# A change to a kernel

A Trainium2 kernel in Tile for eight cores. Each change is traced through the code before it is run; then its result is given, and at the end why.

## The inputs

From the reference program:

~~~python
kernel_name = 'mk_conv_preact_d2_conv_nhwc192_r2_d35baf'
~~~

The reference program's inputs, by name, type and shape, before any split over the cores:

~~~text
x: bfloat16 [2, 128, 128, 96]
L0_conv_w_qkv: bfloat16 [1, 1, 96, 288]
L0_conv_b_qkv: bfloat16 [288]
L0_conv_w_dw: bfloat16 [3, 3, 1, 288]
L0_conv_b_dw: bfloat16 [288]
L0_conv_temperature: bfloat16 [1, 4, 1, 1]
L0_conv_w_out: bfloat16 [1, 1, 96, 96]
L0_conv_b_out: bfloat16 [96]
~~~

## The kernel

This version passes the check below.

~~~python
import contextlib
import numpy as np
import concourse.bass as bass
from concourse import mybir
from concourse.libnrt import PhysicalAddress, get_dma_mask_from_physical, logical_to_physical_core_id
ET = mybir.EngineType
ALU = mybir.AluOpType
ACTF = mybir.ActivationFunctionType
AX = mybir.AxisListType
BF = mybir.dt.bfloat16
F16 = mybir.dt.float16
F32 = mybir.dt.float32
I32 = mybir.dt.int32
G8 = [list(range(8))]
MAGIC = 192.0
BIG = 1.0e30
def input_shard_spec():
    return {}
def _np_bf(a):
    import ml_dtypes
    return np.ascontiguousarray(a).astype(ml_dtypes.bfloat16)
def _consts():
    c = {}
    tab = np.zeros((8, 128, 8), np.float32)
    for r in range(8):
        tab[r, :, 0] = float(r % 4 != 0)
        tab[r, :, 1] = float(r % 4 != 3)
        tab[r, :, 2] = float(r >= 4)
        tab[r, :, 3] = -float(r % 4 == 0)
        tab[r, :, 4] = -float(r % 4 == 3)
        tab[r, :, 5] = -1.0
        tab[r, 0, 5] = -float(r % 4 == 0)
        tab[r, 33, 5] = -float(r % 4 == 3)
    c["tab"] = tab
    idf = np.eye(128, dtype=np.float32)
    ch = np.arange(96)
    g3 = (ch[:, None] // 3 == ch[None, :] // 3).astype(np.float32) / 49152.0
    hmask = np.where(ch[:, None] // 24 == ch[None, :] // 24, 0.0, -BIG).astype(np.float32)
    blk = np.zeros((128, 128), np.float32)
    for t in range(4):
        blk[32 * t:32 * t + 24, 32 * t:32 * t + 32] = 0.5
    big = np.full((128, 3, 24, 3), -BIG, np.float32)
    wgt = np.zeros((128, 3, 24, 3), np.float32)
    dlt = np.zeros((128, 24, 3), np.float32)
    sel = np.zeros((128, 4, 8, 3, 3), np.float32)
    for t in range(4):
        for a in range(24):
            h, ki = divmod(a, 3)
            p = 32 * t + a
            dlt[p, a, :] = 1.0
            sel[p, t, h, ki, :] = 1.0
            for kj in range(3):
                f = h * 9 + ki * 3 + kj
                for b in range(24):
                    h2, ki2 = divmod(b, 3)
                    for kj2 in range(3):
                        f2 = h2 * 9 + ki2 * 3 + kj2
                        wgt[p, 2 - kj, b, kj2] = (8 - f2 % 8) * 16384 + ((t * 8 + h2) * 3 + ki2) * 96 + kj2
                        if f // 8 == f2 // 8 and f != f2:
                            big[p, 2 - kj, b, kj2] = 0.0
    c["cf1"] = np.concatenate([idf, np.pad(g3, ((0, 32), (0, 0))), np.pad(hmask, ((0, 32), (0, 0)))], axis=1)
    c["cf"] = np.concatenate([
        blk, big.reshape(128, -1), wgt.reshape(128, -1), dlt.reshape(128, -1)], axis=1)
    cw = np.array([min(i, 2, 127 - i) + 1 for i in range(128)], np.float32)
    cc = np.array([min(i, 2, 95 - i) + 1 for i in range(96)], np.float32)
    sh = np.zeros((128, 3, 128), np.float32)
    for ki in range(3):
        for i in range(126):
            sh[i, ki, i + ki] = 1.0
    row = np.zeros((128, 128 + 384), np.float32)
    row[0, :128] = -MAGIC * cw
    row[0, 128:] = np.tile(cc, 4)
    c["cb1"] = _np_bf(idf)
    c["cb"] = _np_bf(np.concatenate([sh.reshape(128, -1), sel.reshape(128, -1), row], axis=1))
    c["cnt"] = np.ascontiguousarray(cw[:, None] * cc[None, :])
    hm = np.zeros((4, 96), np.float32)
    for i in range(96):
        hm[i // 24, i] = 1.0
    c["hm"] = hm
    c["one"] = _np_bf(np.ones((1, 4096), np.float32))
    return c
def _runs(j):
    res = []
    f, end = 8 * j, 8 * j + 8
    while f < end:
        u, kj = divmod(f, 3)
        if kj == 0 and end - f >= 3:
            n = (end - f) // 3
            res.append((u, n, 0, 3, f - 8 * j))
            f += 3 * n
        else:
            n = min(3 - kj, end - f)
            res.append((u, 1, kj, n, f - 8 * j))
            f += n
    return res
def kernel(tc, ins, outs):
    nc = tc.nc
    C = _consts()
    cd = {k: nc.inline_tensor(v, name="cst_" + k) for k, v in C.items()}
    x = ins["x"].rearrange("b h w c -> (b h) w c")
    of = outs[0].rearrange("b h w c -> (b h) w c")
    w_qkv = ins["L0_conv_w_qkv"].rearrange("a b c o -> (a b c) o")
    b_qkv = ins["L0_conv_b_qkv"].rearrange("(a o) -> a o", a=1)
    w_dw = ins["L0_conv_w_dw"].rearrange("a b c o -> c (a b o)")
    b_dw = ins["L0_conv_b_dw"].rearrange("(a o) -> a o", a=1)
    temp = ins["L0_conv_temperature"].rearrange("a h b c -> h (a b c)")
    w_out = ins["L0_conv_w_out"].rearrange("a b c o -> (a b c) o")
    b_out = ins["L0_conv_b_out"].rearrange("(a o) -> a o", a=1)
    pid = nc.sync.partition_id()
    pida = nc.scalar.partition_id()
    pidv = nc.vector.partition_id()
    v = nc.vector
    act = nc.scalar
    pe = nc.tensor
    gp = nc.gpsimd
    with tc.sbuf_pool(name="sb", bufs=1) as P, tc.sbuf_pool(name="sb2", bufs=2) as P2, contextlib.ExitStack() as ctx:
        ph1 = contextlib.ExitStack()
        P1 = ph1.enter_context(tc.sbuf_pool(name="sb1", bufs=1))
        man = contextlib.ExitStack()
        man.enter_context(tc.manual_schedule(engines={ET.PE, ET.DVE, ET.Activation, ET.SP}))
        xs = P.tile([128, 35, 97], BF, name="xs")
        s1 = P1.tile([128, 34, 97], BF, name="s1")
        s2 = P1.tile([128, 34, 97], BF, name="s2")
        cb1 = P.tile([128, 128], BF, name="cb1")
        cf1 = P.tile([128, 320], F32, name="cf1")
        tabt = P.tile([128, 8], F32, name="tabt")
        v.memset(xs[:, :, 96:97], 1.0)
        for q in range(4):
            nc.sync.dma_start(out=xs[:, 1 + 8 * q:9 + 8 * q, 0:96],
                              in_=x[bass.ds(pid * 32 + 8 * q, 8), :, :].rearrange("h w c -> w h c"))
        act.dma_start(out=cb1[:], in_=cd["cb1"][:, :])
        act.dma_start(out=xs[:, 33:35, 0:96], in_=x[bass.ds((pida * 32 + 32) % 256, 2), :, :].rearrange("h w c -> w h c"))
        act.dma_start(out=tabt[:], in_=cd["tab"][bass.ds(pida, 1), :, :].rearrange("a p f -> (a p) f"))
        act.dma_start(out=xs[:, 0:1, 0:96], in_=x[bass.ds((pida * 32 + 255) % 256, 1), :, :].rearrange("h w c -> w h c"))
        wq = P.tile([97, 288], BF, name="wq")
        dwb = P1.tile([97, 9, 288], BF, name="dwb")
        mh = P.tile([128, 2], F32, name="mh")
        gp.memset(mh[:], -0.5)
        sb1 = P.tile([97, 2], F32, name="sb1")
        gp.memset(sb1[:], 1.0)
        onesb = P.tile([128, 128], BF, name="onesb")
        gp.memset(onesb[:], 1.0)
        xT = P1.tile([97, 36, 130], BF, name="xT")
        gp.memset(xT[:, 0:1, :], 0.0)
        gp.memset(xT[:, 35:36, :], 0.0)
        gp.memset(xT[:, :, 0:1], 0.0)
        gp.memset(xT[:, :, 129:130], 0.0)
        ones = P.tile([128, 128], F32, name="ones")
        gp.memset(ones[:], 1.0)
        x1b = P.tile([128, 32, 97], BF, name="x1b")
        gp.memset(x1b[:, :, 96:97], 1.0)
        gp.dma_start(out=cf1[:], in_=cd["cf1"][:, :])
        gp.dma_start(out=wq[0:96, :], in_=w_qkv)
        gp.dma_start(out=wq[96:97, :], in_=b_qkv)
        bdw = P.tile([97, 288], BF, name="bdw")
        gp.dma_start(out=bdw[96:97, :], in_=b_dw)
        mt = P.tile([97, 96], BF, name="mt")
        gp.dma_start(out=mt[96:97, :], in_=b_out)
        wo = P.tile([96, 96], BF, name="wo")
        gp.dma_start(out=wo[:], in_=w_out)
        tmp4 = P.tile([4, 1], BF, name="tmp4")
        gp.dma_start(out=tmp4[:], in_=temp)
        hm = P.tile([4, 96], F32, name="hm")
        gp.dma_start(out=hm[:], in_=cd["hm"][:, :])
        idb = cb1[:]
        idf = cf1[:, 0:128]
        g3 = cf1[0:96, 128:224]
        hmask = cf1[0:96, 224:320]
        tmf = P.tile([4, 1], F32, name="tmf")
        gp.tensor_copy(tmf[:], tmp4[:])
        vS = P1.tile([97, 32, 128], BF, name="vS")
        for q in range(4):
            lo, hi = 8 * q, (8 * q + 8 if q < 3 else 34)
            if q == 3:
                v.tensor_scalar(xs[:, 33:35, :], xs[:, 33:35, :], tabt[:, 1:2], None, ALU.mult)
                v.tensor_scalar(xs[:, 0:1, :], xs[:, 0:1, :], tabt[:, 0:1], None, ALU.mult)
            nc.sync.dma_start(out=s1[0:127, lo:hi, :], in_=xs[1:128, 1 + lo:1 + hi, :])
        for q in range(4):
            lo, hi = 8 * q, (8 * q + 8 if q < 3 else 34)
            nc.sync.dma_start(out=s2[0:126, lo:hi, :], in_=xs[2:128, 1 + lo:1 + hi, :])
        cb = P.tile([128, C["cb"].shape[1]], BF, name="cb")
        cnt = P.tile([128, 96], F32, name="cnt")
        cf = P.tile([128, C["cf"].shape[1]], F32, name="cf")
        idh = P.tile([128, 128], F16, name="idh")
        gp.tensor_copy(idh[:], cb1[:])
        o = 0
        sh = cb[:, o:o + 384].rearrange("p (a b) -> p a b", a=3); o += 384
        sel = cb[:, o:o + 288].rearrange("p (a b) -> p a b", b=3); o += 288
        cwr = cb[0:1, o:o + 128]; o += 128
        ccr = cb[0:1, o:o + 384]; o += 384
        o = 0
        blk = cf[:, o:o + 128]; o += 128
        bigm = cf[:, o:o + 216].rearrange("p (a b c) -> p a b c", a=3, b=24); o += 216
        wgt = cf[:, o:o + 216].rearrange("p (a b c) -> p a b c", a=3, b=24); o += 216
        dlt = cf[:, o:o + 72].rearrange("p (b c) -> p b c", b=24); o += 72
        W9 = P1.tile([97, 9, 288], BF, name="W9")
        Wp = P1.tile([97, 9, 288], BF, name="Wp")
        W9f = W9[:].rearrange("p a b -> p (a b)")
        Wpf = Wp[:].rearrange("p a b -> p (a b)")
        def stats_payload(ptile, name):
            pay = P.tile([96, 2], F32, name=name)
            junk = P.tile([96, 96], F32, name=name + "j")
            act.copy(pay[:, 0:1], ptile[0:96, 96:97])
            v.scalar_tensor_tensor(junk[:], ptile[0:96, 0:96], 1.0, idf[0:96, 0:96], ALU.mult, ALU.mult, accum_out=pay[:, 1:2])
            return pay
        def exchange(pay, n, name):
            gat = P.tile([96, 8, n], F32, name=name)
            with tc.collective(replica_groups=G8, shared_outs=[gat[:]], sems=1) as cc:
                inc = cc.remote_dma_broadcast_einops(gat[:], pay[:], remote_sem=cc.sems[0], repeat="R p f -> S p R f")
                cc.wait_inc(cc.sems[0], inc, acquire=[gat[:]])
            return gat
        def total(gat, n, name):
            tot = P.tile([96, n], F32, name=name + "t")
            v.tensor_reduce(tot[:], gat[:, bass.ds((pidv // 4) * 4, 4), :].rearrange("p r f -> p f r"), axis=AX.X, op=ALU.add)
            return tot
        def rstd_mean(ps, name, out):
            mv = P.tile([96, 2], F32, name=name + "mv")
            v.tensor_copy(mv[:], ps)
            msq = P.tile([96, 1], F32, name=name + "q")
            v.tensor_tensor(msq[:], mv[:, 0:1], mv[:, 0:1], ALU.mult)
            v.scalar_tensor_tensor(msq[:], mv[:, 1:2], 1e-5, msq[:], ALU.add, ALU.subtract)
            gp.tensor_tensor(out[:, 0:1], msq[:], mh[0:96, 0:1], ALU.pow)
            return mv
        HD = [(0, 0), (1, 0), (2, 0), (0, 1), (1, 1), (2, 1), (1, -1), (2, -1), (0, 2), (1, 2), (2, 2), (1, -2), (2, -2)]
        Ab = P1.tile([97, 13, 97], BF, name="Ab")
        with tc.psum_pool(name="ps_m", bufs=1) as PM:
            with tc.psum_pool(name="ps_a", bufs=1) as PA:
                st1 = PA.tile([97, 97], F32, name="st1")
                A0 = PA.tile([97, 2, 97], F32, name="A0")
                A1 = PA.tile([97, 3, 97], F32, name="A1")
                A2 = PA.tile([97, 3, 97], F32, name="A2")
                Am1 = PA.tile([97, 2, 97], F32, name="Am1")
                Am2 = PA.tile([97, 2, 97], F32, name="Am2")
                Dm = P.tile([97, 97], BF, name="Dm")
                nm_ = [0]
                def mtile():
                    nm_[0] += 1
                    return PM.tile([128, 512], F32, name=f"m{nm_[0] % 2}")
                def mA(which, h):
                    f, l = h == 0, h == 31
                    if which == 0:
                        pe.matmul(A0[:], xs[:, 1 + h, :], xs[:, 2 + h:4 + h, :], start=f, stop=l)
                    elif which == 1:
                        pe.matmul(A1[:], xs[0:127, 1 + h, :], s1[0:127, h:h + 3, :], start=f, stop=l)
                    elif which == 2:
                        pe.matmul(A2[:], xs[0:126, 1 + h, :], s2[0:126, h:h + 3, :], start=f, stop=l)
                    elif which == 3:
                        pe.matmul(Am1[:], s1[0:127, h, :], xs[0:127, 2 + h:4 + h, :], start=f, stop=l)
                    else:
                        pe.matmul(Am2[:], s2[0:126, h, :], xs[0:126, 2 + h:4 + h, :], start=f, stop=l)
                def tr(i):
                    n = 8 if i < 4 else 2
                    mb_ = mtile()[0:97, :].bitcast(BF).rearrange("p (a b) -> p a b", b=128)
                    for k in range(n):
                        src = 1 + 8 * i + k if i < 4 else (0, 33)[k]
                        pe.transpose(mb_[:, k, :], xs[:, src, :], idb)
                    if i == 4:
                        act.copy(xT[:, 1, 1:129], mb_[:, 0, :])
                        act.copy(xT[:, 34, 1:129], mb_[:, 1, :])
                    elif i % 2 == 0:
                        act.copy(xT[:, 2 + 8 * i:10 + 8 * i, 1:129], mb_)
                    else:
                        v.tensor_copy(xT[:, 2 + 8 * i:10 + 8 * i, 1:129], mb_)
                def wmul(i):
                    v.tensor_tensor(W9[:, 3 * i:3 * i + 3, :], dwb[:, 3 * i:3 * i + 3, :],
                                    wq[:].unsqueeze(1).broadcast_to([97, 3, 288]), ALU.mult)
                    if i == 1:
                        v.tensor_tensor(W9[96:97, 4, :], W9[96:97, 4, :], bdw[96:97, :], ALU.add)
                def gn1():
                    tot1 = total(gat1, 2, "gat1")
                    m = mtile()
                    pe.matmul(m[0:96, 0:2], g3, tot1[:], start=True, stop=True)
                    mv = rstd_mean(m[0:96, 0:2], "g1", sb1[0:96, :])
                    v.tensor_scalar(Dm[:], idf[0:97, 0:97], sb1[:, 0:1], None, ALU.mult)
                    v.scalar_tensor_tensor(Dm[0:96, 96:97], mv[:, 0:1], -1.0, sb1[0:96, 0:1], ALU.mult, ALU.mult)
                def wprime(i):
                    m = mtile()
                    pe.matmul(m[0:97, 0:432], Dm[:], W9f[:, 432 * i:432 * i + 432], start=True, stop=True)
                    if i % 2 == 0:
                        act.copy(Wpf[:, 432 * i:432 * i + 432], m[0:97, 0:432])
                    else:
                        v.tensor_copy(Wpf[:, 432 * i:432 * i + 432], m[0:97, 0:432])
                for q in range(4):
                    for h in range(8 * q, 8 * q + 8):
                        pe.matmul(st1[:], xs[:, 1 + h, :], xs[:, 1 + h, :], start=(h == 0), stop=(h == 31))
                    tr(q)
                    if q == 0:
                        act.dma_start(out=dwb[:].rearrange("p a b -> p (a b)"), in_=w_dw.broadcast_to([97, 2592]))
                pay1 = stats_payload(st1, "pay1")
                gat1 = exchange(pay1, 2, "gat1")
                act.activation(Ab[:, 0, :], st1[:], ACTF.Copy, scale=0.5)
                tr(4)
                for h in range(32):
                    mA(0, h)
                for i in range(3):
                    wmul(i)
                v.tensor_copy(Ab[:, 1:3, :], A0[:])
                for h in range(32):
                    if h == 26:
                        gn1()
                    mA(1, h)
                act.copy(Ab[:, 3:6, :], A1[:])
                for h in range(32):
                    if h >= 10 and h % 4 == 2:
                        wprime((h - 10) // 4)
                    mA(3, h)
                v.tensor_copy(Ab[:, 6:8, :], Am1[:])
                act.dma_start(out=vS[96:97, :, :].rearrange("p a b -> p (a b)"), in_=cd["one"][:, :])
                act.dma_start(out=cb[:], in_=cd["cb"][:, :])
                act.dma_start(out=cnt[:], in_=cd["cnt"][:, :])
                act.dma_start(out=cf[:], in_=cd["cf"][:, :])
                for h in range(16):
                    mA(2, h)
                ph = [mtile() for i in range(2)]
                for k in range(3):
                    pe.matmul(ph[0][:, 0:192], xT[:, 2, k:k + 128], Wp[:, 6 + k, 0:192], start=(k == 0), stop=(k == 2))
                for k in range(3):
                    pe.matmul(ph[0][:, 192:384], xT[:, 33, k:k + 128], Wp[:, k, 0:192], start=(k == 0), stop=(k == 2))
                for k in range(3):
                    pe.matmul(ph[1][0:34, 0:192], xT[:, k:k + 34, 1], Wp[:, 3 * k + 2, 0:192], start=(k == 0), stop=(k == 2))
                for k in range(3):
                    pe.matmul(ph[1][0:34, 192:384], xT[:, k:k + 34, 128], Wp[:, 3 * k, 0:192], start=(k == 0), stop=(k == 2))
                nph = P1.tile([128, 4, 192], BF, name="nph")
                rph = P1.tile([128, 4, 288], BF, name="rph")
                grp = [(ph[0], 0, 128, 3), (ph[0], 192, 128, 4), (ph[1], 0, 34, 5), (ph[1], 192, 34, 5)]
                for i, (pt, co, n, tcol) in enumerate(grp):
                    v.tensor_scalar(nph[0:n, i, :], pt[0:n, co:co + 192], tabt[0:n, tcol:tcol + 1], None, ALU.mult)
                for i in range(2):
                    n = (128, 34)[i]
                    pv = ph[i][0:n, 0:384].rearrange("p (a b) -> p a b", b=192)
                    act.copy(rph[0:n, 2 * i:2 * i + 2, 0:96], pv[:, :, 0:96])
                    act.activation(rph[0:n, 2 * i:2 * i + 2, 96:288], pv, ACTF.Copy, scale=0.5)
                for h in range(16, 32):
                    mA(2, h)
                v.tensor_copy(Ab[:, 8:11, :], A2[:])
                for h in range(32):
                    mA(4, h)
                act.copy(Ab[:, 11:13, :], Am2[:])
            with tc.psum_pool(name="ps_y", bufs=1) as PY:
                Yp = [PY.tile([97, 2, 192], F32, name=f"yp{i}") for i in range(5)]
                gk = PY.tile([96, 288], F32, name="gk")
                Y = P1.tile([97, 9, 192], BF, name="Y")
                for t9 in range(9):
                    ty, tx = divmod(t9, 3)
                    use = [(i, (ty - dy) * 3 + tx - dx) for i, (dy, dx) in enumerate(HD)
                           if 0 <= ty - dy < 3 and 0 <= tx - dx < 3]
                    for n_, (i, tp) in enumerate(use):
                        pe.matmul(Yp[t9 // 2][:, t9 % 2, :], Ab[:, i, :], Wp[:, tp, 0:192], start=(n_ == 0), stop=(n_ == len(use) - 1))
                    if t9 % 2 == 1 or t9 == 8:
                        b_ = t9 // 2
                        w_ = 2 if t9 % 2 else 1
                        if b_ % 2 == 0:
                            act.copy(Y[:, 2 * b_:2 * b_ + w_, :], Yp[b_][:, 0:w_, :])
                        else:
                            v.tensor_copy(Y[:, 2 * b_:2 * b_ + w_, :], Yp[b_][:, 0:w_, :])
                for i, (pt, co, n, tcol) in enumerate(grp):
                    pe.matmul(gk[:, 0:192].rearrange("p (a b) -> p a b", b=96), nph[0:n, i, 96:192],
                              rph[0:n, i, :].rearrange("p (a b) -> p a b", b=96)[:, 0:3:2, :], start=(i == 0), stop=False)
                for t9 in range(9):
                    pe.matmul(gk[:, 0:192], Wp[:, t9, 96:192], Y[:, t9, :], start=False, stop=False)
                    pe.matmul(gk[:, 0:96], Y[:, t9, 96:192], Wp[:, t9, 0:96], start=False, stop=(t9 == 8))
                for i, (pt, co, n, tcol) in enumerate(grp):
                    pe.matmul(gk[:, 192:288], nph[0:n, i, 0:96], rph[0:n, i, 96:192], start=(i == 0), stop=False)
                for t9 in range(9):
                    pe.matmul(gk[:, 192:288], Wp[:, t9, 0:96], Y[:, t9, 0:96], start=False, stop=(t9 == 8))
                pay2 = P.tile([96, 98], F32, name="pay2")
                junk2 = P.tile([96, 96], F32, name="junk2")
                act.copy(pay2[:, 0:96], gk[:, 0:96])
                v.scalar_tensor_tensor(junk2[:], gk[:, 96:192], 1.0, idf[0:96, 0:96], ALU.mult, ALU.mult, accum_out=pay2[:, 96:97])
                v.scalar_tensor_tensor(junk2[:], gk[:, 192:288], 1.0, idf[0:96, 0:96], ALU.mult, ALU.mult, accum_out=pay2[:, 97:98])
        gat2 = exchange(pay2, 98, "gat2")
        x1 = P.tile([128, 32, 96], F32, name="x1")
        with tc.psum_pool(name="ps_d", bufs=1) as PD, tc.psum_pool(name="ps_v", bufs=3) as PV, tc.psum_pool(name="ps_o", bufs=3) as PO:
            def vblock(b):
                pv = PV.tile([96, 512], F32, name="pv")
                for t9 in range(9):
                    ky, kx = divmod(t9, 3)
                    pe.matmul(pv[:].rearrange("p (a b) -> p a b", b=128), Wp[:, t9, 192:288],
                              xT[:, 4 * b + ky + 1:4 * b + ky + 5, kx:kx + 128], start=(t9 == 0), stop=(t9 == 8))
                act.copy(vS[0:96, 4 * b:4 * b + 4, :], pv[:].rearrange("p (a b) -> p a b", b=128))
            st2 = PD.tile([96, 97], F32, name="st2")
            def oproj(b):
                po = PO.tile([128, 4, 96], F32, name="po")
                for i in range(4):
                    pe.matmul(po[:, i, :], vS[:, 4 * b + i, :], mt[:], start=True, stop=True)
                v.tensor_tensor(x1[:, 4 * b:4 * b + 4, :], po[:], xs[:, 1 + 4 * b:5 + 4 * b, 0:96], ALU.add)
                act.copy(x1b[:, 4 * b:4 * b + 4, 0:96], x1[:, 4 * b:4 * b + 4, :])
            def ostat(b):
                for i in range(4):
                    r = 4 * b + i
                    pe.matmul(st2[:], x1b[:, r, 0:96], x1b[:, r, :], start=(r == 0), stop=(r == 31))
            tps = PD.tile([96, 96], F32, name="lp")
            pe.matmul(tps[:, 0:1], hm[:], tmf[:], start=True, stop=True)
            t96 = P.tile([96, 1], F32, name="t96")
            v.tensor_copy(t96[:], tps[:, 0:1])
            vblock(0)
            vblock(1)
            tot2 = total(gat2, 98, "gat2")
            rn = P.tile([96, 2], F32, name="rn")
            v.tensor_scalar(rn[:], tot2[:, 96:98], 2.0, 1e-24, ALU.mult, ALU.max)
            gp.tensor_tensor(rn[:], rn[:], mh[0:96, 0:2], ALU.pow)
            rqt = P.tile([96, 1], F32, name="rqt")
            v.tensor_tensor(rqt[:], rn[:, 1:2], t96[:], ALU.mult)
            dk = P.tile([96, 96], F32, name="dk")
            v.tensor_scalar(dk[:], idf[0:96, 0:96], rn[:, 0:1], None, ALU.mult)
            vblock(2)
            lp = PD.tile([96, 96], F32, name="lp")
            pe.matmul(lp[:], tot2[:, 0:96], dk[:], start=True, stop=True)
            lg = P.tile([96, 96], F32, name="lg")
            v.scalar_tensor_tensor(lg[:], lp[:], rqt[:], hmask, ALU.mult, ALU.add)
            nm = P.tile([96, 1], F32, name="nm")
            v.tensor_reduce(nm[:], lg[:], axis=AX.X, op=ALU.max, negate=True)
            ex = P.tile([96, 96], F32, name="ex")
            ssum = P.tile([96, 1], F32, name="ssum")
            act.activation(ex[:], lg[:], ACTF.Exp, bias=nm[:], scale=1.0, accum_out=ssum[:])
            sqd = P.tile([96, 1], F32, name="sqd")
            act.activation(sqd[:], ssum[:], ACTF.Sqrt)
            rs = P.tile([96, 1], F32, name="rs")
            v.reciprocal(rs[:], ssum[:])
            pr = P.tile([96, 96], BF, name="pr")
            v.tensor_scalar(pr[:], ex[:], rs[:], None, ALU.mult)
            vblock(3)
            vblock(4)
            mtp = PD.tile([96, 96], F32, name="lp")
            pe.matmul(mtp[:], pr[:], wo[:], start=True, stop=True)
            v.tensor_copy(mt[0:96, :], mtp[:])
            vblock(5)
            for b in range(3):
                oproj(b)
            vblock(6)
            for b in range(3, 6):
                oproj(b)
            for b in range(3):
                ostat(b)
            vblock(7)
            oproj(6)
            for b in range(3, 6):
                ostat(b)
            oproj(7)
            ostat(6)
            ostat(7)
            pay3 = stats_payload(st2, "pay3")
        ph1.close()
        gat3 = exchange(pay3, 2, "gat3")
        tot3 = total(gat3, 2, "gat3")
        GS = P.tile([128, 4, 8, 3, 96], F16, name="GS")
        base = P.tile([128, 32, 96], BF, name="base")
        cntb = P.tile([128, 96], F32, name="cntb")
        gp.tensor_scalar(cntb[:], cnt[:], tabt[:, 2:3], None, ALU.mult)
        GA = GS[:].rearrange("p t h k c -> p t (h k) c")
        c8 = P.tile([128, 36], F32, name="c8")
        offi = P.tile([1, 2, 20], I32, name="offi")
        PH = ctx.enter_context(tc.psum_pool(name="ps_h", bufs=1))
        bets = [PH.tile([128, 336], F32, name=f"bet{p}") for p in range(2)]
        rq_ = PH.tile([128, 2, 216], F32, name="rq")
        rqs = [rq_[:, p, :] for p in range(2)]
        for p in range(2):
            v.memset(bets[p][64 * p:64 * p + 64, :], 0.0)
        with tc.psum_pool(name="ps_f", bufs=1) as PF, tc.psum_pool(name="ps_g", bufs=3) as PG:
            mb = PF.tile([128, 2, 96], F32, name="mb")
            warm = PF.tile([96, 512], F32, name="warm")
            for k in range(2):
                tk = tot3[:, k:k + 1]
                pe.matmul(mb[:, k, :], bass.AP(tensor=tk.tensor, offset=tk.offset, ap=[list(tk.ap[0]), [0, 128]]), g3, start=True, stop=True)
            mbs = P.tile([128, 2, 96], F32, name="mbs")
            act.copy(mbs[:, 0, :], mb[:, 0, :])
            var = P.tile([128, 96], F32, name="var")
            v.tensor_tensor(var[:], mbs[:, 0, :], mb[:, 0, :], ALU.mult)
            v.scalar_tensor_tensor(var[:], mb[:, 1, :], 1e-5, var[:], ALU.add, ALU.subtract)
            act.activation(var[:], var[:], ACTF.Sqrt)
            v.reciprocal(mbs[:, 1, :], var[:])
            v.tensor_tensor(mbs[:, 0, :], mbs[:, 0, :], mbs[:, 1, :], ALU.mult)
            def gn2(e, t, h0, h1):
                n = h1 - h0
                gt = P2.tile([128, 8, 96], F32, name="gt" + "01"[e is gp])
                e.tensor_tensor(gt[:, 0:n, :], x1[:, 8 * t + h0:8 * t + h1, :], mbs[:, 1, :].unsqueeze(1).broadcast_to([128, n, 96]), ALU.mult)
                e.tensor_tensor(GS[:, t, h0:h1, 0, :], gt[:, 0:n, :], mbs[:, 0, :].unsqueeze(1).broadcast_to([128, n, 96]), ALU.subtract)
            def shift1(t):
                nc.sync.dma_start(out=GS[0:127, t, :, 1, :], in_=GS[1:128, t, :, 0, :])
            def shift(t, ki, e):
                for k in range(2):
                    pg = PG.tile([128, 4, 96], F32, name="pg")
                    pe.matmul(pg[0:126, :, :], idh[:, ki:ki + 126], GS[:, t, 4 * k:4 * k + 4, 0, :], start=True, stop=True)
                    (act.copy if e is act else v.tensor_copy)(GS[0:126, t, 4 * k:4 * k + 4, ki, :], pg[0:126, :, :])
            def gram(p, lo, hi):
                et = bets[p][:, 120:336].rearrange("p (a b c) -> p a b c", a=3, b=24)
                bt = bets[p][:, 0:120].rearrange("p (a b) -> p a b", b=5)
                if lo == 2:
                    for kj, c_, first, last in ((0, 0, 1, 0), (0, 1, 0, 1), (1, 1, 1, 0), (1, 94, 0, 1), (2, 94, 1, 0), (2, 95, 0, 1)):
                        for t in (2 * p, 2 * p + 1):
                            pe.matmul(et[32 * t:32 * t + 24, 2 - kj, :, :], GA[0:126, t, :, c_], GA[0:126, t, :, c_ - kj:c_ - kj + 3],
                                      start=bool(first), stop=bool(last), tile_position=(0, 32 * t))
                for c_ in range(lo, hi):
                    for t in (2 * p, 2 * p + 1):
                        pe.matmul(bt[32 * t:32 * t + 24, :, :], GA[0:126, t, :, c_], GA[0:126, t, :, c_ - 2:c_ + 3],
                                  start=(c_ == 2), stop=(c_ == 93), tile_position=(0, 32 * t))
            def argmin(p):
                lo, hi = 64 * p, 64 * p + 64
                q = slice(lo, hi)
                gm = P.tile([128, 3, 24, 3], F32, name=f"gm{p}")
                ets = P.tile([128, 216], F32, name=f"ets{p}")
                act.copy(ets[q], bets[p][q, 120:336])
                if p:
                    yield None
                b0 = bets[p][q, 0:120].rearrange("p (a b) -> p a b", b=5)[:, 0:24, 0:3]
                bs = bass.AP(tensor=b0.tensor, offset=b0.offset, ap=[list(b0.ap[0]), [1, 3], list(b0.ap[1]), [1, 3]])
                v.tensor_tensor(gm[q], bs, ets[q].rearrange("p (a b c) -> p a b c", a=3, b=24), ALU.add)
                dg = P.tile([128, 24, 3], F32, name=f"dg{p}")
                g0 = gm[q, 0, :, :]
                gd = bass.AP(tensor=g0.tensor, offset=g0.offset + 2 * 72, ap=[list(g0.ap[0]), [3, 24], [-71, 3]])
                v.tensor_tensor(dg[q], gd, dlt[q], ALU.mult)
                sq = rqs[p][q, 144:216]
                yield lambda: pe.matmul(sq, blk[q, lo:hi], dg[q].rearrange("p a b -> p (a b)"), start=True, stop=True)
                D = P.tile([128, 3, 72], F32, name=f"D{p}")
                v.tensor_tensor(D[q].rearrange("p a b -> p (a b)"), gm[q].rearrange("p a b c -> p (a b c)"),
                                bigm[q].rearrange("p a b c -> p (a b c)"), ALU.add)
                v.tensor_tensor(D[q], D[q], sq.unsqueeze(1).broadcast_to([64, 3, 72]), ALU.subtract)
                yield None
                mx = P.tile([128, 3], F32, name=f"mx{p}")
                v.tensor_reduce(mx[q], D[q], axis=AX.X, op=ALU.max)
                wgv = wgt.rearrange("p a b c -> p a (b c)")
                for k in range(3):
                    v.scalar_tensor_tensor(D[q, k, :], D[q, k, :], mx[q, k:k + 1], wgv[q, k, :], ALU.is_equal, ALU.mult)
                yield None
                nn = P.tile([128, 3], F32, name=f"nn{p}")
                v.tensor_reduce(nn[q], D[q], axis=AX.X, op=ALU.max)
                ns = P.tile([128, 48, 3], F32, name=f"ns{p}")
                n0 = nn[q]
                nr = bass.AP(tensor=n0.tensor, offset=n0.offset + 2, ap=[list(n0.ap[0]), [0, 48], [-1, 3]])
                v.tensor_tensor(ns[q], sel[q, 48 * p:48 * p + 48, :], nr, ALU.mult)
                rr = rqs[p][:, 0:144]
                yield lambda: pe.matmul(rr, ones[q], ns[q].rearrange("p a b -> p (a b)"), start=True, stop=True)
                rr = rr.rearrange("p (a b) -> p a b", b=8)
                um = P.tile([128, 18], F32, name=f"um{p}")
                v.tensor_reduce(um[:], rr, axis=AX.X, op=ALU.min)
                umi = P.tile([1, 18], I32, name=f"umi{p}")
                v.tensor_copy(umi[:], um[0:1, :])
                v.tensor_scalar(offi[0:1, p, 0:18], umi[:], 16383, None, ALU.bitwise_and)
                yield None
                ec = P.tile([128, 18, 8], F32, name=f"ec{p}")
                cp = c8[:, 18 * p:18 * p + 18]
                v.tensor_tensor(ec[:], rr, um[:].unsqueeze(2).broadcast_to([128, 18, 8]), ALU.is_equal)
                v.tensor_reduce(cp, ec[:], axis=AX.X, op=ALU.add)
                v.tensor_scalar(cp, cp, 0.125, None, ALU.mult)
                yield None
            gn2(gp, 1, 4, 8)
            gn2(v, 0, 0, 8)
            gn2(v, 1, 0, 4)
            gn2(gp, 3, 4, 8)
            for i in range(3):
                pe.matmul(warm[:, 0:192], mbs[:, 0, :], mbs[:].rearrange("p a b -> p (a b)"), start=True, stop=True)
            shift(0, 1, act)
            shift(0, 2, act)
            shift(1, 1, v)
            shift(1, 2, act)
            gn2(v, 2, 0, 8)
            gn2(v, 3, 0, 4)
            shift1(2)
            shift1(3)
            for t in range(4):
                bt_ = P2.tile([128, 8, 96], F32, name="bt_")
                gp.tensor_tensor(bt_[:], GS[:, t, :, 0, :], cntb[:].unsqueeze(1).broadcast_to([128, 8, 96]), ALU.mult)
                gp.tensor_tensor(base[:, 8 * t:8 * t + 8, :], bt_[:], x1[:, 8 * t:8 * t + 8, :], ALU.add)
            gram(0, 2, 94)
            am = argmin(0)
            f = next(am)
            shift(2, 2, act)
            shift(3, 2, act)
        lands = []
        chunks = []
        for t in range(4):
            for (h0, h1) in ([(0, 2), (2, 4), (4, 8)], [(0, 4), (4, 8)], [(0, 4), (4, 8)], [(0, 4), (4, 7), (7, 8)])[t]:
                chunks.append((t, h0, h1))
        lands = [nc.dram_tensor(f"land{n}", [8, h1 - h0, 128, 96], BF) for n, (t, h0, h1) in enumerate(chunks)]
        GF = GS[:].rearrange("p t h k c -> p (t h k c)")
        BIAS = MAGIC - 0.5
        mg = P.tile([128, 1], F32, name="mg")
        v.memset(mg[:], BIAS)
        with tc.sbuf_pool(name="sb3", bufs=2) as P3, tc.sbuf_pool(name="sb5", bufs=3) as P5, \
                tc.sbuf_pool(name="sb4", bufs=8) as P4, tc.psum_pool(name="ps_z", bufs=3) as PZ:
            man.close()
            man.enter_context(tc.manual_schedule(engines={ET.PE, ET.DVE, ET.Activation, ET.SP, ET.Pool}))
            cc = ctx.enter_context(tc.collective(replica_groups=G8, shared_outs=[l_[:, :, :, :] for l_ in lands], sems=len(chunks)))
            fls = {}
            regs = {}
            ON_POOL = range(1, 36, 2)
            ON_DVE = ()
            def product(t, j):
                if j == 0:
                    fls[t] = P3.tile([128, 72, 94], BF, name="fl")
                i = 9 * t + j
                p, ii = divmod(i, 18)
                if ii == 0:
                    _, regs[p] = nc.values_load_multi_w_load_instructions(
                        offi[0:1, p, 0:18], engines=(ET.DVE,), min_val=0, max_val=9216 - 94,
                        skip_runtime_bounds_check_because="each offset is one of the constants in wgt, all within the bounds")
                pr_ = P4.tile([128, 8, 94], F16, name="pr_")
                mu = GF[0:126, bass.ds(regs[p][ii], 94)]
                gu = GS[0:126, t, :, :, :].rearrange("p h k c -> p (h k) c")
                for (u, nu, kj, nkj, q) in _runs(j):
                    i0 = gu[:, u:u + nu, :]
                    oo = pr_[0:126, q:q + nu * nkj, :].rearrange("p (a b) c -> p a b c", a=nu)
                    if nu == 1:
                        ap0 = bass.AP(tensor=i0.tensor, offset=i0.offset + kj, ap=[list(i0.ap[0]), [1, nkj], [1, 94]])
                        v.tensor_tensor(oo[:, 0], ap0, mu.unsqueeze(1).broadcast_to([126, nkj, 94]), ALU.mult)
                    else:
                        ap0 = bass.AP(tensor=i0.tensor, offset=i0.offset + kj, ap=[list(i0.ap[0]), list(i0.ap[1]), [1, nkj], [1, 94]])
                        v.tensor_tensor(oo, ap0, mu.unsqueeze(1).unsqueeze(1).broadcast_to([126, nu, nkj, 94]), ALU.mult)
                if i == 0:
                    next(am0)
                dst = fls[t][0:126, 8 * j:8 * j + 8, :]
                if i in ON_POOL:
                    gp.tensor_scalar(dst, pr_[0:126, :, :], c8[0:126, i:i + 1], BIAS, ALU.mult, ALU.add)
                elif i in ON_DVE:
                    v.tensor_scalar(dst, pr_[0:126, :, :], c8[0:126, i:i + 1], BIAS, ALU.mult, ALU.add)
                else:
                    act.activation(dst, pr_[0:126, :, :], ACTF.Identity, bias=mg[0:126, :], scale=c8[0:126, i:i + 1])
                if i == 2:
                    next(am)
            def fold(n):
                t, h0, h1 = chunks[n]
                nh = h1 - h0
                flk = fls[t][:].rearrange("p (h k) c -> p h k c", k=9)
                pz = PZ.tile([128, 4, 96], F32, name="pz")
                pe.matmul(pz[:, 0:nh, :].rearrange("p a b -> p (a b)"), cwr, ccr[:, 0:96 * nh], start=True, stop=False)
                pe.matmul(pz[:, 0:nh, :].rearrange("p a b -> p (a b)"), idb, base[:, 8 * t + h0:8 * t + h1, :].rearrange("p a b -> p (a b)"), start=False, stop=False)
                for k in range(9):
                    ki, kj = divmod(k, 3)
                    pe.matmul(pz[:, 0:nh, kj:kj + 94], sh[0:126, ki, :], flk[0:126, h0:h1, k, :], start=False, stop=(k == 8))
                return pz
            def send(n, pz):
                t, h0, h1 = chunks[n]
                nh = h1 - h0
                res = P5.tile([128, 4, 96], BF, name="res")
                act.copy(res[:, 0:nh, :], pz[:, 0:nh, :])
                for arm in tc.SwitchCoreId([ET.Pool, ET.SP], n=256):
                    r = arm.logical % 8
                    b0 = arm.logical - r
                    tp = logical_to_physical_core_id(b0, arm.node_id_4)
                    pa = PhysicalAddress.from_phys(tp, node_id=arm.node_id_4)
                    masks = [get_dma_mask_from_physical(logical_to_physical_core_id(b0 + k, arm.node_id_4), tp) for k in range(8)]
                    if r:
                        dst, src = lands[n][r].rearrange("h w c -> w h c"), res[:, 0:nh, :]
                        cc.remote_dma(dst, src, remote_sem=cc.sems[n],
                                      pid=pa.pnc, routing_id=pa.rid, dma_engine_mask=masks[r])
                    else:
                        cc.wait_entry_barrier(synchronizes=[lands[n][:, :, :, :]])
                        nc.sync.dma_start(out=of[8 * t + h0:8 * t + h1].rearrange("h w c -> w h c"), in_=res[:, 0:nh, :])
                        cc.wait_inc(cc.sems[n], sum(bin(m).count("1") for m in masks[1:]), acquire=[lands[n][:, :, :, :]])
                        ov_ = of.rearrange("(k t h) w c -> t k h (w c)", t=4, h=8)
                        nc.sync.dma_start(out=ov_[t, 1:8, h0:h1], in_=lands[n][1:8].rearrange("k h w c -> k h (w c)"))
            f()
            next(am)
            next(am)
            f = next(am)
            gram(1, 2, 26)
            f()
            next(am)
            gram(1, 26, 94)
            am0, am = am, argmin(1)
            pend = []
            nxt = 0
            for i in range(36):
                t, j = divmod(i, 9)
                product(t, j)
                for q in range((7, 9, 10, 12, 14, 16).count(i)):
                    f = next(am)
                    if f:
                        f()
                if pend and pend[0][0] <= i:
                    send(*pend.pop(0)[1:])
                while nxt < len(chunks) and 8 * (i - 9 * chunks[nxt][0]) + 8 >= 9 * chunks[nxt][2]:
                    pend.append((i + (3, 3, 4, 4)[min(nxt, 3)], nxt, fold(nxt)))
                    nxt += 1
            for p_ in pend:
                send(*p_[1:])
            man.close()
~~~

## The check

Each version is built for the chip and then run in the instruction-level simulator with its race detector on. The run must end, and the outputs must be finite and agree with the reference within bounds. A version can fail by a data race, a semaphore race, a deadlock, NaN or inf, wrong values, a read of memory that it has not written, or a refusal by the build. The simulator fills memory that was never written with NaN and refuses most reads of bytes that still belong to an earlier tile. Tile gives a tile its slot at its first write; tiles of one tag take their slots in the order in which the code first writes them, while other ready work may be reordered; a deadlock over slots is found when the kernel is built.

## Change 1, to the kernel above

~~~diff
--- before.py
+++ after.py
@@ -67,17 +67,15 @@
     for ki in range(3):
         for i in range(126):
             sh[i, ki, i + ki] = 1.0
-    row = np.zeros((128, 128 + 384), np.float32)
-    row[0, :128] = -MAGIC * cw
-    row[0, 128:] = np.tile(cc, 4)
+            sh[126, ki, i + ki] = -MAGIC
     c["cb1"] = _np_bf(idf)
-    c["cb"] = _np_bf(np.concatenate([sh.reshape(128, -1), sel.reshape(128, -1), row], axis=1))
+    c["cb"] = _np_bf(np.concatenate([sh.reshape(128, -1), sel.reshape(128, -1)], axis=1))
     c["cnt"] = np.ascontiguousarray(cw[:, None] * cc[None, :])
     hm = np.zeros((4, 96), np.float32)
     for i in range(96):
         hm[i // 24, i] = 1.0
     c["hm"] = hm
-    c["one"] = _np_bf(np.ones((1, 4096), np.float32))
+    c["one"] = _np_bf(np.ones((1, 72 * 94), np.float32))
     return c
 def _runs(j):
     res = []
@@ -186,8 +184,6 @@
         o = 0
         sh = cb[:, o:o + 384].rearrange("p (a b) -> p a b", a=3); o += 384
         sel = cb[:, o:o + 288].rearrange("p (a b) -> p a b", b=3); o += 288
-        cwr = cb[0:1, o:o + 128]; o += 128
-        ccr = cb[0:1, o:o + 384]; o += 384
         o = 0
         blk = cf[:, o:o + 128]; o += 128
         bigm = cf[:, o:o + 216].rearrange("p (a b c) -> p a b c", a=3, b=24); o += 216
@@ -305,7 +301,7 @@
                         wprime((h - 10) // 4)
                     mA(3, h)
                 v.tensor_copy(Ab[:, 6:8, :], Am1[:])
-                act.dma_start(out=vS[96:97, :, :].rearrange("p a b -> p (a b)"), in_=cd["one"][:, :])
+                act.dma_start(out=vS[96:97, :, :].rearrange("p a b -> p (a b)"), in_=cd["one"][:, 0:4096])
                 act.dma_start(out=cb[:], in_=cd["cb"][:, :])
                 act.dma_start(out=cnt[:], in_=cd["cnt"][:, :])
                 act.dma_start(out=cf[:], in_=cd["cf"][:, :])
@@ -447,6 +443,9 @@
         base = P.tile([128, 32, 96], BF, name="base")
         cntb = P.tile([128, 96], F32, name="cntb")
         gp.tensor_scalar(cntb[:], cnt[:], tabt[:, 2:3], None, ALU.mult)
+        fl2 = [P.tile([128, 72, 94], BF, name=f"fl{k}") for k in range(2)]
+        for k in range(2):
+            nc.sync.dma_start(out=fl2[k][126:127, :, :].rearrange("p a b -> p (a b)"), in_=cd["one"][:, :])
         GA = GS[:].rearrange("p t h k c -> p t (h k) c")
         c8 = P.tile([128, 36], F32, name="c8")
         offi = P.tile([1, 2, 20], I32, name="offi")
@@ -576,7 +575,7 @@
         BIAS = MAGIC - 0.5
         mg = P.tile([128, 1], F32, name="mg")
         v.memset(mg[:], BIAS)
-        with tc.sbuf_pool(name="sb3", bufs=2) as P3, tc.sbuf_pool(name="sb5", bufs=3) as P5, \
+        with tc.sbuf_pool(name="sb5", bufs=3) as P5, \
                 tc.sbuf_pool(name="sb4", bufs=8) as P4, tc.psum_pool(name="ps_z", bufs=3) as PZ:
             man.close()
             man.enter_context(tc.manual_schedule(engines={ET.PE, ET.DVE, ET.Activation, ET.SP, ET.Pool}))
@@ -585,9 +584,13 @@
             regs = {}
             ON_POOL = range(1, 36, 2)
             ON_DVE = ()
+            wm = PH.tile([96, 512], F32, name="wm")
+            def keep(n):
+                for i in range(n):
+                    pe.matmul(wm[:, 0:485], x1b[:, 0, 0:96], x1b[:, 0:5, :].rearrange("p a b -> p (a b)"), start=True, stop=True)
             def product(t, j):
                 if j == 0:
-                    fls[t] = P3.tile([128, 72, 94], BF, name="fl")
+                    fls[t] = fl2[t % 2]
                 i = 9 * t + j
                 p, ii = divmod(i, 18)
                 if ii == 0:
@@ -622,11 +625,10 @@
                 nh = h1 - h0
                 flk = fls[t][:].rearrange("p (h k) c -> p h k c", k=9)
                 pz = PZ.tile([128, 4, 96], F32, name="pz")
-                pe.matmul(pz[:, 0:nh, :].rearrange("p a b -> p (a b)"), cwr, ccr[:, 0:96 * nh], start=True, stop=False)
-                pe.matmul(pz[:, 0:nh, :].rearrange("p a b -> p (a b)"), idb, base[:, 8 * t + h0:8 * t + h1, :].rearrange("p a b -> p (a b)"), start=False, stop=False)
+                pe.matmul(pz[:, 0:nh, :].rearrange("p a b -> p (a b)"), idb, base[:, 8 * t + h0:8 * t + h1, :].rearrange("p a b -> p (a b)"), start=True, stop=False)
                 for k in range(9):
                     ki, kj = divmod(k, 3)
-                    pe.matmul(pz[:, 0:nh, kj:kj + 94], sh[0:126, ki, :], flk[0:126, h0:h1, k, :], start=False, stop=(k == 8))
+                    pe.matmul(pz[:, 0:nh, kj:kj + 94], sh[0:127, ki, :], flk[0:127, h0:h1, k, :], start=False, stop=(k == 8))
                 return pz
             def send(n, pz):
                 t, h0, h1 = chunks[n]
@@ -670,7 +672,8 @@
                 if pend and pend[0][0] <= i:
                     send(*pend.pop(0)[1:])
                 while nxt < len(chunks) and 8 * (i - 9 * chunks[nxt][0]) + 8 >= 9 * chunks[nxt][2]:
-                    pend.append((i + (3, 3, 4, 4)[min(nxt, 3)], nxt, fold(nxt)))
+                    pend.append((i + (3, 3, 2, 3, 3)[min(nxt, 4)], nxt, fold(nxt)))
+                    keep({0: 1, 1: 2, 2: 4}.get(nxt, 0))
                     nxt += 1
             for p_ in pend:
                 send(*p_[1:])
~~~

### Trace

1. The diff, hunk by hunk.
 - `_consts`: `row` goes. `sh[126, ki, i + ki] = -MAGIC` fills row 126 of `sh`. `cb` shrinks from 1184 to 672 columns, and `one` grows from 4096 to 6768.
 - `kernel`: the `cwr` and `ccr` views go. The `vS` load reads `one[:, 0:4096]`.
 - After `cntb`: two tiles `fl0`, `fl1` of [128, 72, 94] bf16 in pool `P`, with an SP DMA of ones into partition 126 of each.
 - Pool `sb3` (tag `fl`, two slots) goes, and `fls[t] = fl2[t % 2]`.
 - `wm`: a new one-bank PSUM tile in `PH`. `keep` adds PE matmuls into it.
 - `fold`: the first matmul goes, `start=True` moves to the `idb` matmul, and the contraction becomes 127 rows.
 - Send delays become 3, 3, 2, 3, 3, and `keep` runs after folds 0 to 2.

2. Constants. The views are `sh` at 0:384 and `sel` at 384:672. The `cb` tile takes its width from `C["cb"].shape[1]` = 384 + 288 = 672, so load and views agree. `cwr` and `ccr` were read only in `fold`, and both reads are gone. `vS[96:97]` has 32*128 = 4096 elements, matching the new slice. -192 is exact in bf16.

3. Is the subtracted correction still the same? Formerly it was `-MAGIC * cw` times `cc`. Now, for each (ki, kj), row 126 of `fl` is 1 and row 126 of `sh` is -192 at columns ki to ki+125. These are the output partitions that receive a real row i = partition - ki.
 The destination is `pz[:, 0:nh, kj:kj + 94]`, so each of the 94 columns gets -192 once per kj. Partition 0 is reached only by ki=0, giving 1; partition 2 by three, giving 3; partition 127 only by ki=2, giving 1. That equals `cw`. Column 0 is reached by kj=0 only, and column 95 by kj=2 only, which equals `cc`. Each matmul adds (fl - 192) where it formerly added fl, so the totals match and partial sums are smaller.

4. Does `start=True` cover everything that the later matmuls accumulate into? The `idb` matmul writes 128 partitions by `96 * nh` columns, the superset of every `kj:kj + 94` window. The Trainium skill says in its PSUM page that the first matmul clears the written bits of the bank in the written quadrants and overwrites, and that later ones add where bits are set. All nine later matmuls therefore add. `stop` stays at k == 8.

5. Who writes row 126 before it is read? `fl2[k][126:127, :, :]` flattened is 72*94 = 6768 elements, the size of `one`, so every (h, k, c) of the row holds 1.0. Products write `fls[t][0:126, 8 * j:8 * j + 8, :]` and never row 126, so the row survives into t = 2 and 3. At fold 0 (i = 2) the moving operand is `flk[0:127, 0:2, k, :]`, i.e. first-axis rows 0 to 17. Products j = 0, 1, 2 wrote rows 0 to 23 of partitions 0 to 125, and the DMA wrote 126. Nothing unwritten is read. Tile tracks the RAW from the SP DMA to the PE read and supplies its semaphore.

6. Reuse: could product(2, 0) at i = 18 overwrite `fl2[0]` while a fold of t = 0 reads it? Formerly slot rotation ordered this. Now it is a WAR inside one live tile, which access history tracks. The last t = 0 reader is fold 2, emitted at i = 8 on PE. The writer on ACT waits for matmuls that depend only on products up to i = 8, so there is no cycle.

7. Space. Two tiles are 27072 bytes, as before in `sb3`, but now in `P`, which lives beside `P1`. In the worst reading all pools are charged together. `P` is about 76 KB plus 27 KB: GS 18432, x1 12288, xs 6790, x1b 6208, base 6144, the argmin tiles about 8.6 KB, and the rest small. `P2` is 18 KB and `P1` 56 KB. That is near 178 KB; even `sb4` and `sb5`, 12032 and 2304, leave it well below 208 KiB.

8. PSUM. `PH` holds bet0, bet1 and rq: three banks. During `ps_f` (2) and `ps_g` (3) the count is 8. Does `wm` make it nine? `wm` is first written in `keep` after fold 0, after those pools have closed, and a slot is given at first write. Then live banks are 3 + 1 + 3 of `ps_z` = 7. Only a reservation for the pool's whole life would refuse this; nothing printed shows one, though it remains the residual doubt.

9. `keep` operands: stationary `x1b[:, 0, 0:96]`, moving 5*97 = 485 contiguous columns, output 96 by 485 fp32 = 1940 bytes, within one bank. Both are bf16 in SBUF over 128 partitions. `x1b` is fully written: columns 0:96 by `act.copy`, column 96 by the memset. `wm` has no other user, so no second engine meets PE in that bank.

10. Send schedule. Folds occur at i = 2, 4, 8, 13, 17, 22, 26, 31, 34, 35. Sends fall at 5, 7, 10, 16, 20, 25, 29, 34, then 8 and 9 at the end. With three `pz` slots, could a fold wait on a later send? Fold 3 (i = 13) needs send 0 (i = 5); fold 8 (i = 34) needs send 5 (25); fold 9 needs send 6 (29). Every release precedes its claimant.
 Send 2 at i = 10 puts its `act.copy` before product 10's ACT work has any bearing on fold 2, which needs products 0 to 8 only. `argmin(1)` yields PE work at later points, none of which fold 2 needs. The order of sends and `cc.sems[n]` is unchanged, so each wait still matches its own chunk.

11. The added SP DMAs precede `shift1(2)` and `shift1(3)` and have no inputs from later work, so they add no cycle. The destination is reached by DMA, so starting at partition 126 imposes no engine limit.

12. Forecast: a pass. The riskiest new access is the PE read of `flk[0:127, ...]`, closed by the full-row DMA into `fl2[k][126:127, :, :]` and the product's 0:126 limit. The remaining risk is a refusal over the ninth `wm` bank if pools were charged for life.

Verdict before the run: it passes the check (chance of passing: 83 in 100).

### Result

The version was refused by the build.

~~~text
ValueError: Not enough space for pool "ps_g" with 6 kb per partition, max_allocated=0 in MemoryType.PSUM. There was 2 banks left
Pool allocated at kernel.py:500
~~~

## Trying a fix

The message says that `ps_g` needs 6 kb per partition, three 2 KiB banks for `pg` with `bufs=3`, while 2 banks are left. `PH` is entered before `ps_f` and `ps_g`, and holds `bet0`, `bet1` and `rq`. The added `wm = PH.tile([96, 512], F32, name="wm")` makes four banks. `ps_f` takes two for `mb` and `warm`, so 8 - 4 - 2 = 2. The first write of `wm` comes later in `keep`, but the pool's space is charged for its life, which settles the doubt of step 8. The repair must keep `wm` out of any pool open beside `ps_g`. A one-bank pool opened with `ps_z` does so and leaves the buffering of `pg` and the `keep` matmuls unchanged.

~~~diff
--- before.py
+++ after.py
@@ -577,5 +577,6 @@
         v.memset(mg[:], BIAS)
         with tc.sbuf_pool(name="sb5", bufs=3) as P5, \
-                tc.sbuf_pool(name="sb4", bufs=8) as P4, tc.psum_pool(name="ps_z", bufs=3) as PZ:
+                tc.sbuf_pool(name="sb4", bufs=8) as P4, tc.psum_pool(name="ps_z", bufs=3) as PZ, \
+                tc.psum_pool(name="ps_w", bufs=1) as PW:
             man.close()
             man.enter_context(tc.manual_schedule(engines={ET.PE, ET.DVE, ET.Activation, ET.SP, ET.Pool}))
@@ -585,5 +586,5 @@
             ON_POOL = range(1, 36, 2)
             ON_DVE = ()
-            wm = PH.tile([96, 512], F32, name="wm")
+            wm = PW.tile([96, 512], F32, name="wm")
             def keep(n):
                 for i in range(n):
~~~

`PH` returns to three banks, so `ps_f` and `ps_g` fill exactly eight. Later `PH`, `ps_z` and `ps_w` need 3 + 3 + 1 = 7. The new pool reuses a bank only after the earlier pools close, with Tile ordering the old readers. SBUF with `fl0` and `fl1` beside `P1` is near 179 KB, below 208 KiB. A refusal that this one hid, in the row 126 loads or the new send order, remains possible but looks unlikely. Chance of passing: 88 in 100.

The patched version passed the check.

The run confirms that the overflow is gone and that the patched version passes, though not on a chip. The patch cures the fault for the check, adds no ordering line and gives up no part of the change. "The repair must keep `wm` out of any pool open beside `ps_g`" is too strong: by the bank sum, `bufs=2` for `ps_g` would also fit, at the price of one `pg` buffer.

## Why change 1 failed

A PSUM pool reserves banks for all its tags, times `bufs`, from its opening until it closes. The message shows this: its count of free banks fits only if `ps_h` is already charged for a tag whose `tile()` call comes later. Assigning a slot at first write acts inside that reservation. Before the change `ps_h`, `ps_f` and `ps_g` together took exactly 3 + 2 + 3 = 8 banks.

On a chip. The build refuses this version, so no program exists and nothing reaches a chip.

The trace in hindsight. Step 8 went wrong. It asked the deciding question, whether `wm` makes nine banks, and dismissed it because "a slot is given at first write". It added that nothing printed shows a reservation for the pool's life.

The printed layout gave a reason for more caution. The pools `ps_m` and `ps_a` fill exactly 2 + 6 = 8 banks, `ps_d`, `ps_v` and `ps_o` fill 2 + 3 + 3 = 8, and accumulators for one phase get pools of their own. With no spare bank, a tag added to a pool that spans the phase needed stronger support than a rule about slots.

Step 12 named this refusal as the remaining risk, but the forecast ranked it too low.

Step 10 is also loose. At i = 10 `product(t, j)` is issued before `send`, so product 10's ACT work comes before send 2's `act.copy`. The PE work of `argmin(1)` is not all later: the first of its two matmuls is issued at i = 7, before fold 2 at i = 8, and the second at i = 12. Fold 2 needs neither result, so the conclusion stands, and the patched version passed with these send delays.

To carry over. When a change adds a PSUM tag to a long-lived pool, count that bank in every phase in which the pool is open, including phases before the tile is created or written.
